# A change to a kernel

A Trainium2 kernel in raw Bass for eight cores. Each change is traced through the code before it is run; then its result is given, and at the end why.

## The inputs

The reference program's inputs, by name, type and shape, before any split over the cores:

~~~text
x: float32 [16, 1024, 256]
adj: float32 [16, 1024, 1024]
nodemask: int32 [16, 1024]
L0_gnn_W: float32 [256, 256]
L0_gnn_a1: float32 [256]
L0_gnn_a2: float32 [256]
L0_gnn_g1: float32 [1024]
L0_gnn_b1: float32 [1024]
L0_gnn_g2: float32 [1024]
L0_gnn_b2: float32 [1024]
L0_gnn_g3: float32 [256]
L0_gnn_b3: float32 [256]
L1_gnn_eps: float32 [1]
L1_gnn_W1: float32 [256, 512]
L1_gnn_b1: float32 [512]
L1_gnn_W2: float32 [512, 256]
L1_gnn_b2: float32 [256]
L2_gnn_W: float32 [256, 256]
L3_gnn_weight: float32 [256, 256]
L3_gnn_bias: float32 [256]
~~~

## The kernel

This version passes the check below. Parts that the changes do not touch are left out, as marked.

~~~python
import math
from contextlib import ExitStack
import concourse.bass as bass
from concourse import mybir
ACT = mybir.ActivationFunctionType
ALU = mybir.AluOpType
F32 = mybir.dt.float32
F16 = mybir.dt.float16
BF16 = mybir.dt.bfloat16
I32 = mybir.dt.int32
AX = mybir.AxisListType.X
P = 128
CORES = 8
# ... lines 14 to 21 left out
        self.B, self.N, self.D = x.shape
        self.H = w1.shape[1]
        self.T = self.N // P
# ... lines 25 to 52 left out
def nodes_block(nc, S, x, wt, w, a12, keep, wh_dram, wh_stored):
    B, N, D, T, KD = S.B, S.N, S.D, S.T, S.KD
# ... lines 55 to 58 left out
    with ExitStack() as ctx:
        sb = lambda name, shape, dt: ctx.enter_context(nc.sbuf_tensor(name, shape, dt))
        ps = lambda name, shape, dt: ctx.enter_context(nc.psum_tensor(name, shape, dt))
        sem = lambda name: ctx.enter_context(nc.semaphore(name))
# ... lines 63 to 91 left out
        h_ready, h_turned, hth_ready, htl_ready = sem("a_h_ready"), sem("a_h_turned"), sem("a_hth_ready"), sem("a_htl_ready")
# ... lines 93 to 97 left out
        nodes = lambda k: slice(k * N // 2, (k + 1) * N // 2)
# ... lines 99 to 104 left out
        def _(e):
# ... lines 106 to 113 left out
            for i in range(-2, B):
                if i + 2 + XS < B:
                    e.wait_ge(h_ready, (i + 3) * T)
# ... lines 117 to 122 left out
        def _(e):
# ... lines 124 to 132 left out
            for b in range(B):
                e.wait_ge(ln_var, b + 1)
                after(e, h_ready, (b - 1) * T)
                e.tensor_tensor(rstd[:, b % 2, :], ve[:], keep["minus_half"][:, 0:T], ALU.pow).then_inc(ln_rstd, 1)
        @block.vector
        def _(e):
            def shifts(b):
                e.wait_ge(ln_rstd, b + 1)
                after(e, h_ready, (b - 1) * T)
# ... lines 142 to 150 left out
            def wh_low(b, g):
# ... lines 152 to 155 left out
                parts, whole = tiles_of(whs, b, g, True)
                e.tensor_tensor(parts[:, :, 1, :], whole, parts[:, :, 0, :], ALU.subtract).then_inc(low_done, 1)
# ... lines 158 to 178 left out
            for c, col in enumerate((keep["ecol"], keep["fcol"])):
                e.tensor_tensor(col[:].rearrange("p t b -> p b t"), ef_ps[:, :, :, c], ef_low[:, :, :, c], ALU.add)
        @block.scalar
        def _(e):
            def h_values(b, tiles):
# ... lines 184 to 186 left out
                for t in tiles:
                    e.activation(h[:, t, :], xin[b % XS][:, t, :], ACT.Relu, bias=shift[:, b % 2, t:t + 1],
                                 scale=rstd[:, b % 2, t:t + 1]).then_inc(h_ready, 1)
# ... lines 190 to 195 left out
            def take(b, g):
# ... lines 197 to 202 left out
                if g in LOW:
                    parts, whole = tiles_of(whs if b else wh, b, g, True)
                    e.activation(parts[:, :, 0, :] if b else parts, whole, ACT.Copy).then_inc(high_done, 1)
# ... lines 206 to 216 left out
        def _(e):
# ... lines 218 to 224 left out
            def turn(b, k):
                e.wait_ge(h_ready, (b + 1) * T)
# ... lines 227 to 231 left out
            def products(dst, parts):
                for n, (ht, part) in enumerate(parts):
                    mm = e.matmul(dst[:, 0:part.shape[-1]], ht, part, start=(n == 0), stop=(n == len(parts) - 1), skip_group_check=True)
                return mm
            def ef(b):
                for t in range(T):
                    tile = slice(t * P, (t + 1) * P)
                    mm = products(ef_ps[:, b, t, :], [part for k in range(KD) for part in (
                        (hth[b % 2][:, k, tile], u_parts[:, k, :]), (htl[b % 2][:, k, tile], u_parts[:, k, 0:2]))])
                mm.then_inc(ef_graphs, 1)
            def wh_pairs(b, gs):
                for g in gs:
                    if b * G + g >= BANKS:
                        after_pair(e, *divmod(b * G + g - BANKS, G))
                    for t in (g, g + G):
                        hi, lo = (part[b % 2][:, :, t * P:(t + 1) * P] for part in (hth, htl))
                        mm = products(bank_of(b, g)[:, t // G, :], [part for k in range(KD) for part in (
# ... lines 249 to 267 left out
def tables_block(nc, S, vecs, keep, ahead, first_logits, wh_stored, wh_dram, e_dram, tau_dram, adj_t):
    B, N, T = S.B, S.N, S.T
# ... lines 270 to 272 left out
    with ExitStack() as ctx:
        sb = lambda name, shape, dt: ctx.enter_context(nc.sbuf_tensor(name, shape, dt))
        ps = lambda name, shape, dt: ctx.enter_context(nc.psum_tensor(name, shape, dt))
        sem = lambda name: ctx.enter_context(nc.semaphore(name))
# ... lines 277 to 290 left out
        D = sb("b_D", [P, T, B], F32)
# ... lines 292 to 334 left out
        def _(e):
# ... lines 336 to 350 left out
            for stored in wh_stored:
                e.wait_ge(stored, 16 * (B // 2))
# ... lines 353 to 402 left out
        def _(e):
            for b in range(B):
                e.wait_ge(tau_loaded[b % TAUS], (b // TAUS + 1) * 16)
                for k, t in enumerate(SIGNED):
# ... lines 407 to 416 left out
        def _(e):
# ... lines 418 to 470 left out
            parts = [put(e.tensor_copy(cell(k), src)) for k, c, src in srcs]
            lefts = []
            for (k, c, src), part in zip(srcs, parts):
                need(part)
# ... lines 475 to 489 left out
            parts = [put(e.tensor_copy(cell(k + 1), left[:, c])) for k, c, src in srcs]
# ... lines 491 to 495 left out
            for (k, c, src), part in zip(srcs, parts):
                need(part)
# ... lines 498 to 507 left out
            e.tensor_scalar(mom[:, SIGNED.start:SIGNED.stop:SIGNED.step, :, 0:7], mom[:, SIGNED.start:SIGNED.stop:SIGNED.step, :, 0:7],
# ... lines 509 to 540 left out
            for b in range(B):
                e.wait_ge(tau_loaded[b % TAUS], (b // TAUS + 1) * 16)
                for k, t in enumerate(COMPARED):
# ... lines 544 to 650 left out
def attend_block(nc, S, keep, ahead, first_logits, wh_dram, e_dram, z_dram, g3b3, early, x, adj_t, weights):
    B, N, D, T, KD, OWN = S.B, S.N, S.D, S.T, S.KD, S.OWN
# ... lines 653 to 657 left out
    with ExitStack() as ctx:
        sb = lambda name, shape, dt: ctx.enter_context(nc.sbuf_tensor(name, shape, dt))
        ps = lambda name, shape, dt: ctx.enter_context(nc.psum_tensor(name, shape, dt))
        sem = lambda name: ctx.enter_context(nc.semaphore(name))
# ... lines 662 to 705 left out
        half = lambda h: slice(h * HALF, (h + 1) * HALF)
        here = lambda b: 0 <= b < B
        @block.sync
        def _(e):
# ... lines 710 to 717 left out
            for g in range(TILES):
# ... lines 719 to 731 left out
                if t == 5 and FIRST_EARLY <= b < FIRST_EARLY + 4:
                    q, h = divmod(b - FIRST_EARLY, 2)
                    part = slice(h * T // 2, (h + 1) * T // 2)
                    e.dma_start(early["zx"][q][:, part, :],
                                x[q].rearrange("(t p) d -> p t d", p=P)[:, part, :]).then_inc(early_loaded, 16)
# ... lines 737 to 750 left out
            def add(b, t):
                if here(b):
                    add_prob(e, b, t)
# ... lines 754 to 765 left out
        def _(e):
            def products(b, t):
# ... lines 768 to 776 left out
                for o in range(KD):
                    if t == 0:
                        after(e, u_taken, (b - 1) * KD + o + 1)
                    own = slice(o * P, (o + 1) * P)
# ... lines 781 to 786 left out
                    for n, (w, p, h) in enumerate(terms):
# ... lines 788 to 990 left out
            def add(b, t):
                if here(b):
                    add_prob(e, b, t)
# ... lines 994 to 1151 left out
def layers_block(nc, S, x, adj, adj_t, mask, b1c, b2r, b3r, eps, keep, ahead, early, out):
    B, N, D, T, KD, H, KH = S.OWN, S.N, S.D, S.T, S.KD, S.H, S.KH
# ... lines 1154 to 1174 left out
    for q in range(2):
        order += [("sup", q, g) for g in range(2)] + [("out", q, 0)]
        order += turned_in(3, 1) if q == 0 else []
        order += [("out", q, 1)]
    place = {key: n for n, key in enumerate(order)}
    with ExitStack() as ctx:
        sb = lambda name, shape, dt: ctx.enter_context(nc.sbuf_tensor(name, shape, dt))
        ps = lambda name, shape, dt: ctx.enter_context(nc.psum_tensor(name, shape, dt))
        sem = lambda name: ctx.enter_context(nc.semaphore(name))
        ident, ident16, norm3 = keep["ident"], keep["ident16"], keep["norm3"]
        two = lambda name, shape, dt: [sb(f"d_{name}{q}", shape, dt) for q in range(2)]
        xs = [ahead["wh"][0], early["x1"]]
        adjt, y, own = early["adjt"], early["y"], early["own"]
        hh, hl = two("hh", [P, T, D], F16), two("hl", [P, T, D], F16)
        hth = [ahead["wh"][1][:].rearrange("p t d -> p (t d)").bitcast(F16).rearrange("p (q k n) -> p q k n", q=2, k=KD)[:, q] for q in range(2)]
        htl = [ahead["eb"][q][:].bitcast(F16).rearrange("p (k n) -> p k n", k=KD) for q in range(2)]
        zx = early["zx"]
        zparts = [zx[q][:].rearrange("p t d -> p (t d)").bitcast(F16).rearrange("p (c k n) -> p c k n", c=2, k=KD) for q in range(2)]
        zh, zl = [v[:, 0] for v in zparts], [v[:, 1] for v in zparts]
        hidh, hidl = two("hidh", [P, KH, N], F16), two("hidl", [P, KH, N], F16)
        in_f32 = lambda buf: buf[:].rearrange("p f n -> p (f n)").bitcast(F32).rearrange("p (k n) -> p k n", k=KD)
        elu, up = [in_f32(hidh[q]) for q in range(2)], [in_f32(hidl[q]) for q in range(2)]
        suph = [hidh[q][:].rearrange("p f n -> p (f n)")[:, 0:T * D].rearrange("p (t d) -> p t d", t=T) for q in range(2)]
        supl = [hidl[q][:].rearrange("p f n -> p (f n)")[:, 0:T * D].rearrange("p (t d) -> p t d", t=T) for q in range(2)]
        kept, neg = two("kept", [P, N], BF16), two("neg", [P, N], BF16)
        maski = sb("d_maski", [P, N], I32)
        z, tmp = (own[q][:].rearrange("p k n -> p (k n)").rearrange("p (t d) -> p t d", t=T) for q in range(2))
        hid32 = tmp.rearrange("p t d -> p (t d)").rearrange("p (a n) -> p a n", a=2)
        adjr = ahead["adjr"]
        h32 = {(1, 0): z, (1, 1): z, (2, 0): z, (2, 1): tmp, (3, 0): tmp, (3, 1): tmp}
        normed = lambda layer, q: (zx if layer == 1 else xs)[q]
        pth, ptl = sb("d_pth", [P, 2, T, P], F16), sb("d_ptl", [P, 2, T, P], F16)
        w1h, w1l = sb("d_w1h", [P, KD, H], F16), sb("d_w1l", [P, KD, H], F16)
        w2h, w2l = sb("d_w2h", [P, KH, D], F16), sb("d_w2l", [P, KH, D], F16)
        wlh, wll = sb("d_wlh", [P, KD, D], F16), sb("d_wll", [P, KD, D], F16)
        w3h, w3l = sb("d_w3h", [P, KD, D], F16), sb("d_w3l", [P, KD, D], F16)
        b1 = sb("d_b1", [P, KH], F32)
        bias = sb("d_bias", [P, 2, D], F32)
        wide_bias = lambda n: bias[:, n, :].unsqueeze(1).to_broadcast([P, T, D])
        eps1 = sb("d_eps1", [P, 1], F32)
        diah, dial = sb("d_diah", [P, P], F16), sb("d_dial", [P, P], F16)
        st, small, sums = sb("d_st", [P, T, 6], F32), sb("d_small", [P, 4, T], F32), sb("d_sums", [P, T], F32)
        ve, rstd, shift = (sb(f"d_{n}", [P, T], F32) for n in ("ve", "rstd", "shift"))
        rowmax, negmax = sb("d_rowmax", [P, 2], F32), sb("d_negmax", [P, 2], F32)
        rowsum, rinv = sb("d_rowsum", [P, 4], F32), sb("d_rinv", [P, 4], F32)
        bank = [ps(f"d_bank{k}", [P, N], F32) for k in range(BANKS)]
        dia32 = keep["C"][:].rearrange("p t b -> p (t b)")
        w_hi, w_lo, setup = sem("d_w_hi"), sem("d_w_lo"), sem("d_setup")
        consts_loaded, bias_added = sem("d_consts_loaded"), sem("d_bias_added")
        norm_exp, norm_up, elu_up = sem("d_norm_exp"), sem("d_norm_up"), sem("d_elu_up")
        x_moved = sem("d_x_moved")
        adjt_loaded = [[sem(f"d_adjt_loaded{q}{h}") for h in range(2)] for q in range(2)]
        row_loaded = [sem(f"d_row_loaded{k}") for k in range(RING)]
        row_kept = sem("d_row_kept")
        mask_loaded, neg_ready, kept_ready = sem("d_mask_loaded"), sem("d_neg_ready"), sem("d_kept_ready")
        ln_stats, ln_small, ln_var = sem("d_ln_stats"), sem("d_ln_small"), sem("d_ln_var")
        ln_rstd, ln_shift = sem("d_ln_rstd"), sem("d_ln_shift")
        h_ready, hh_ready, hl_ready = sem("d_h_ready"), sem("d_hh_ready"), sem("d_hl_ready")
        bank_full, bank_free = sem("d_bank_full"), sem("d_bank_free")
        hi_done = sem("d_hi_done")
        first_ends, first_var, first_rstd, first_shift, first_hh = (
            sem(f"d_first_{n}") for n in ("ends", "var", "rstd", "shift", "hh"))
        hid32_done, hidh_done = sem("d_hid32_done"), sem("d_hidh_done")
# ... lines 1238 to 1243 stand in the diff
        free = lambda key: place[key] + 1 + BANKS
        hi = lambda key: highs.index(key) + 1
        tile = lambda key: bank[place[key] % BANKS]
        ln = lambda layer, q: 2 * (layer - 1) + q
        sims = lambda q, s: q * T + s
        @block.sync
        def _(e):
            for dst, src in ((b1[:], b1c), (eps1[:], eps.partition_broadcast(P)), (bias[:, 0, :], b2r[0].partition_broadcast(P)),
                             (bias[:, 1, :], b3r[0].partition_broadcast(P))):
                e.dma_start(dst, src).then_inc(consts_loaded, 16)
            def load_row(g):
                q, s = g // T, g % T
                e.dma_start(adjr[:, g % RING, :], adj[q, s * P:(s + 1) * P, :]).then_inc(row_loaded[g % RING], 16)
            for g in range(RING):
                load_row(g)
            for q in range(2):
                after(e, neg_ready, q)
                e.dma_start(maski[:], mask[q].partition_broadcast(P)).then_inc(mask_loaded, 16)
            for g in range(RING, 2 * T):
                p = g - RING
                e.wait_ge(bank_free, free(("sim", p // T, p % T)))
# ... lines 1265 to 1274 stand in the diff
                part = slice(h * (N // 2), (h + 1) * (N // 2))
                rows = adj_t[q].rearrange("(t p) n -> p t n", p=P)
                e.dma_start(adjt[q][:, tiles, part], rows[:, tiles, part]).then_inc(adjt_loaded[q][h], 16)
            def rstds(n):
                e.wait_ge(ln_var, n + 1)
# ... lines 1280 to 1286 stand in the diff
                for s in range(first, past):
                    g = q * T + s
                    e.wait_ge(row_loaded[g % RING], 16 * (g // RING + 1))
                    row = adjr[:, g % RING, :]
                    e.tensor_tensor(row, row, kept[q][:], ALU.mult).then_inc(row_kept, 1)
            for q in range(2):
                for h in range(2):
                    load_adjt(q, h, slice(T - 1, T))
            for h in range(2):
                mine = slice(h * T // 2, (h + 1) * T // 2)
                e.wait_ge(first_var, h + 1)
                e.tensor_tensor(rstd[:, mine], ve[:, mine], keep["minus_half"][:, mine], ALU.pow).then_inc(first_rstd, 1)
            rstds(ln(1, 1))
            rstds(ln(2, 0))
            mask_rows(0, 0, 6)
            rstds(ln(2, 1))
            mask_rows(0, 6, T)
            mask_rows(1, 0, 6)
            rstds(ln(3, 0))
            mask_rows(1, 6, T)
            add_bias3(0)
            rstds(ln(3, 1))
            add_bias3(1)
        @block.tensor
        def _(e):
            def into(key):
                e.wait_ge(bank_free, place[key] + 1)
                return tile(key)
            def products(dst, parts, last):
                for n, (a, m) in enumerate(parts):
                    mm = e.matmul(dst, a, m, start=(n == 0), stop=(n == len(parts) - 1))
                if last:
                    mm.then_inc(bank_full, 1)
            def add_products(dst, parts, first=False, last=False):
                for n, (a, m) in enumerate(parts):
                    mm = e.matmul(dst, a, m, start=(first and n == 0), stop=(last and n == len(parts) - 1), skip_group_check=True)
                return mm
            halves = [slice(h * 512, (h + 1) * 512) for h in range(N // 512)]
            cut = lambda n: slice(n * P, (n + 1) * P)
            def by_columns(keys, parts, ready):
                for step in range(2):
                    e.wait_ge(*ready[step])
                    for key in keys:
                        dst = tile(key) if step else into(key)
                        for half in halves:
# ... lines 1332 to 1347 stand in the diff
                    dst = into(("up", 0, g))
                    for k in range(KD):
                        e.wait_ge(elu_up, KD * g + k + 1)
                        for t in range(T // 2):
                            mm = e.transpose(dst[:, t * D + k * P:t * D + (k + 1) * P], elu[0][:, k, cut(g * T // 2 + t)], ident[:])
                    mm.then_inc(bank_full, 1)
            def ups(q):
                for k in range(KD):
                    e.wait_ge(elu_up, 2 * KD + k + 1)
                    for g in range(2):
                        dst = tile(("up", q, g)) if k else into(("up", q, g))
                        for t in range(T // 2):
                            mm = e.transpose(dst[:, t * D + k * P:t * D + (k + 1) * P], elu[q][:, k, cut(g * T // 2 + t)], ident[:])
                        if k == KD - 1:
                            mm.then_inc(bank_full, 1)
            def turns(q, layer):
                for name, src, ready in (("hi", hh[q], hh_ready), ("lo", hl[q], hl_ready)):
                    dst = into((f"{name}{layer}", q, 0))
                    dst = dst[:].bitcast(F16).rearrange("p (k n) -> p k n", k=KD)
                    e.wait_ge(ready, ln(layer, q) + 1)
                    for k in range(KD):
                        for t in range(T):
                            mm = e.transpose(dst[:, k, cut(t)], src[:, t, cut(k)], ident16[:])
                    mm.then_inc(bank_full, 1)
            def mlp(key, step, t):
                fs = (KH - 1,) if step else range(KH - 1)
                return [(a[key[1]][:, f, cut(t)], w[:, f, :]) for f in fs for a, w in ((hidh, w2h), (hidh, w2l), (hidl, w2h))]
            def values(q, r):
                dst = into(("pv", q, r))
                e.wait_ge(bank_free, free(("turn", q, r)))
                products(dst[:, 0:D], [(a[:, r % 2, t, :], m[q][:, t, :]) for t in range(T)
                                       for a, m in ((pth, hh), (pth, hl), (ptl, hh))], True)
            def aggregate_first():
                rows = [into(("agg", 0, d)) for d in range(KD)]
                for g in range(2):
                    e.wait_ge(first_hh, g + 1)
                    for d in range(KD):
                        for h, half in enumerate(halves):
                            if g == 0 and d == 0:
                                e.wait_ge(adjt_loaded[0][h], 16)
                            for t in range(g * T // 2, (g + 1) * T // 2):
                                e.matmul(rows[d][:, half], hh[0][:, t, cut(d)], adjt[0][:, t, half], skip_group_check=True,
                                         start=(t == 0), stop=False)
                ups(1)
                e.wait_ge(setup, 4)
                for d in range(KD):
                    for t in range(T):
                        for dia in (diah, dial):
                            e.matmul(rows[d][:, cut(t)], hh[0][:, t, cut(d)], dia[:], start=False, stop=False, skip_group_check=True)
                e.wait_ge(hl_ready, ln(1, 0) + 1)
                for d in range(KD):
                    for h, half in enumerate(halves):
                        for t in range(T):
                            e.matmul(rows[d][:, half], hl[0][:, t, cut(d)], adjt[0][:, t, half], skip_group_check=True,
                                     start=False, stop=False)
                    for t in range(T):
                        mm = e.matmul(rows[d][:, cut(t)], hl[0][:, t, cut(d)], diah[:], start=False, stop=(t % (T // 2) == T // 2 - 1),
                                      skip_group_check=True)
                    mm.then_inc(bank_full, 1)
            def layer1(q):
                if q == 0:
                    aggregate_first()
                for d in range(KD if q else 0):
                    key = ("agg", q, d)
                    dst = into(key)
                    for a, ready, dias in ((hh[q], hh_ready, (diah, dial)), (hl[q], hl_ready, (diah,))):
                        if d == 0:
                            e.wait_ge(ready, ln(1, q) + 1)
                        for h, half in enumerate(halves):
# ... lines 1417 to 1423 left out
                                    mm = e.matmul(dst[:, cut(t)], a[:, t, cut(d)], dia[:], start=False,
                                                  stop=(a is hl[q] and t == (h + 1) * T // 2 - 1), skip_group_check=True)
                    mm.then_inc(bank_full, 1)
                e.wait_ge(w_lo, 1)
                def hid(key, step, half):
                    return [(w[:, step, cut(key[2])], m[q][:, step, half]) for w, m in ((w1h, zh), (w1l, zh), (w1h, zl))]
                by_columns([("hid", q, f) for f in range(2)], hid,
                           [(bank_free, free(("agg", q, 0))), (bank_free, free(("agg", q, 1)))])
                for f in range(2, KH):
                    key = ("hid", q, f)
                    dst = into(key)
                    for h, half in enumerate(halves):
                        products(dst[:, half], hid(key, 0, half) + hid(key, 1, half), h == len(halves) - 1)
                if q == 1:
                    turns(0, 2)
                e.wait_ge(w_lo, 2)
                by_rows([("mlp", q, 0)], mlp, [(bank_free, free(("hid", q, KH - 2))), (bank_free, free(("hid", q, KH - 1)))])
                if q == 0:
                    by_rows([("mlp", 0, 1)], mlp, [None, None])
            def layer2(q):
                e.wait_ge(bank_free, free(("lo2", q, 0)))
                e.wait_ge(w_lo, 3)
                for d in range(KD):
                    dst = into(("int", q, d))
                    for h, half in enumerate(halves):
                        products(dst[:, half], [(w[:, k, cut(d)], m[q][:, k, half]) for k in range(KD)
                                                for w, m in ((wlh, hth), (wlh, htl), (wll, hth))], h == len(halves) - 1)
                def sim(key, step, half):
                    return [(a[q][:, step, cut(key[2])], m[q][:, step, half])
                            for a, m in ((zh, hth), (zh, htl), (zl, hth))]
                by_columns([("sim", q, s) for s in range(2)], sim,
                           [(bank_free, free(("int", q, 0))), (bank_free, free(("int", q, 1)))])
                for s in range(2, T + 3):
                    if s < T:
                        key = ("sim", q, s)
                        dst = into(key)
                        for h, half in enumerate(halves):
                            products(dst[:, half], sim(key, 0, half) + sim(key, 1, half), h == len(halves) - 1)
                    if s == COVER_AT and q == 0:
                        by_rows([COVER[0]], mlp, [None, None])
                    elif s == COVER_AT:
                        values(0, T - 1)
                    if s <= T + 1:
                        r = s - 2
                        dst = into(("turn", q, r))
                        e.wait_ge(prob_done, sims(q, r) + 1)
                        for t in range(T):
                            mm = e.transpose(dst[:, cut(t)], y[:, r % 2, cut(t)], ident[:])
                        mm.then_inc(bank_full, 1)
                    if s == T + 1:
                        turns(*((1, 2), (0, 3))[q])
                    if s >= 3 and ("pv", q, s - 3) not in COVER:
                        values(q, s - 3)
            def layer3(q):
                e.wait_ge(bank_free, free(("lo3", q, 0)))
                e.wait_ge(w_lo, 4)
                for g in range(2):
                    dst = into(("sup", q, g))
                    for t in range(T // 2):
                        products(dst[:, t * D:(t + 1) * D],
                                 [(a[q][:, k, cut(g * T // 2 + t)], w[:, k, :]) for k in range(KD)
                                  for a, w in ((hth, w3h), (hth, w3l), (htl, w3h))], t == T // 2 - 1)
                def outs(key, step, t):
                    return [(adjt[q][:, m, cut(t)], sp[:, m, :]) for m in range(step * T // 2, (step + 1) * T // 2)
# ... lines 1488 to 1495 stand in the diff
                    layer(q)
        @block.scalar
        def _(e):
            def exps(q):
                for k in range(KD):
                    e.activation(elu[q][:, k, :], own[q][:, k, :], ACT.Exp, bias=norm3[:, 1, k:k + 1],
                                 scale=norm3[:, 0, k:k + 1]).then_inc(norm_exp, 1)
            def first_exps():
                for half in (slice(0, N // 2), slice(N // 2, N)):
                    for k in range(KD):
                        e.activation(elu[0][:, k, half], own[0][:, k, half], ACT.Exp, bias=norm3[:, 1, k:k + 1],
                                     scale=norm3[:, 0, k:k + 1]).then_inc(norm_exp, 1)
            def first_h():
                for h in range(2):
                    e.wait_ge(first_shift, h + 1)
                    for t in range(h * T // 2, (h + 1) * T // 2):
                        last = e.activation(hh[0][:, t, :], zx[0][:, t, :], ACT.Relu, bias=shift[:, t:t + 1], scale=rstd[:, t:t + 1])
                    last.then_inc(first_hh, 1)
                for t in range(T):
                    e.activation(z[:, t, :], zx[0][:, t, :], ACT.Relu, bias=shift[:, t:t + 1], scale=rstd[:, t:t + 1]).then_inc(h_ready, 1)
            def h_values(layer, q):
                n = ln(layer, q)
                if (layer, q) in ((1, 1), (2, 0)):
                    e.wait_ge(hl_ready, n)
                e.wait_ge(ln_shift, n + 1)
                for t in range(T):
                    e.activation(h32[layer, q][:, t, :], normed(layer, q)[:, t, :], ACT.Relu, bias=shift[:, t:t + 1],
                                 scale=rstd[:, t:t + 1]).then_inc(h_ready, 1)
            def h_high(layer, q):
                n = ln(layer, q)
                e.wait_ge(h_ready, n * T + T)
                e.activation(hh[q][:], h32[layer, q], ACT.Copy).then_inc(hh_ready, 1)
            def high(key, dst, src):
                e.wait_ge(bank_full, full(key))
                e.activation(dst, src, ACT.Copy).then_inc(hi_done, 1)
            def turned(q, layer):
                key = (f"hi{layer}", q, 0)
                high(key, hth[q], tile(key)[:].bitcast(F16).rearrange("p (k n) -> p k n", k=KD))
            def layer1(q):
                n, m = ((1, 1), (2, 0))[q]
                e.wait_ge(x_moved, q + 1)
                high(("agg", q, 0), zh[q][:, 0, :], tile(("agg", q, 0))[:])
                if q == 1:
                    h_values(n, m)
                high(("agg", q, 1), zh[q][:, 1, :], tile(("agg", q, 1))[:])
                if q == 0:
                    h_values(n, m)
                else:
                    h_high(n, m)
                for f in range(KH):
                    key = ("hid", q, f)
                    e.wait_ge(bank_full, full(key))
                    if f >= 2 or q == 1:
                        e.wait_ge(bank_free, free(("hid", q, f - 2) if f >= 2 else ("hid", 0, f + 2)))
                    else:
                        e.wait_ge(hl_ready, ln(1, 0) + 1)
                    e.activation(hid32[:, f % 2, :], tile(key)[:], ACT.Relu, bias=b1[:, f:f + 1]).then_inc(hid32_done, 1)
                    if (q, f) == (0, 1):
                        h_high(n, m)
                if q == 1:
                    turned(0, 2)
            def layer2(q):
                n, m = ((2, 1), (3, 0))[q]
# ... lines 1559 to 1591 left out
        def _(e):
# ... lines 1593 to 1602 left out
            def elu_part(q, k, part, n):
                e.tensor_scalar(up[q][:, k, part], own[q][:, k, part], norm3[:, 0, k:k + 1], norm3[:, 2, k:k + 1],
# ... lines 1605 to 1607 left out
                e.scalar_tensor_tensor(elu[q][:, k, part], elu[q][:, k, part], 1.0, up[q][:, k, part],
                                       ALU.min, ALU.max).then_inc(elu_up, 1)
            def first_half_stats(g):
                mine = slice(g * T // 2, (g + 1) * T // 2)
# ... lines 1612 to 1624 left out
            def first_shifts(g):
                mine = slice(g * T // 2, (g + 1) * T // 2)
# ... lines 1627 to 1633 left out
            def first_stats(q):
                for g in range(2):
                    first_x(q, g)
                for g in range(2):
                    e.wait_ge(bank_free, free(("up", q, g)))
                    stats_part(1, q, range(g * T // 2, (g + 1) * T // 2))
            def stats(layer, q):
                row_stats(e, ln(layer, q), T, D, lambda t: normed(layer, q)[:, t, :], st, small, sums, ve,
                          (ln_stats, ln_small, ln_var))
            def stats_part(layer, q, rows):
                for t in rows:
                    e.bn_stats(st[:, t, :], normed(layer, q)[:, t, :]).then_inc(ln_stats, 1)
                if rows[-1] == T - 1:
                    row_stats_end(e, ln(layer, q), T, D, st, small, sums, ve, (ln_stats, ln_small, ln_var))
            def shifts(layer, q):
                n = ln(layer, q)
                e.wait_ge(ln_rstd, n + 1)
                e.scalar_tensor_tensor(shift[:], sums[:], -0.5, rstd[:], ALU.mult, ALU.mult).then_inc(ln_shift, 1)
            def h_low(layer, q):
                e.wait_ge(hh_ready, ln(layer, q) + 1)
                e.tensor_tensor(hl[q][:], h32[layer, q], hh[q][:], ALU.subtract).then_inc(hl_ready, 1)
            def low(key, dst, src, high):
                e.wait_ge(hi_done, hi(key))
                e.tensor_tensor(dst, src, high, ALU.subtract).then_inc(bank_free, 1)
            def z_low(key):
                name, q, d = key
                low(key, zl[q][:, d, :], tile(key)[:], zh[q][:, d, :])
            def hidden_low(q, f):
                n = q * KH + f
                e.wait_ge(hid32_done, n + 1)
                e.tensor_copy(hidh[q][:, f, :], hid32[:, f % 2, :]).then_inc(hidh_done, 1)
                e.wait_ge(hidh_done, n + 1)
                e.tensor_tensor(hidl[q][:, f, :], hid32[:, f % 2, :], hidh[q][:, f, :], ALU.subtract).then_inc(bank_free, 1)
            def sup_low(q, g):
                key = ("sup", q, g)
                part = slice(g * T // 2, (g + 1) * T // 2)
                low(key, supl[q][:, part, :], tile(key)[:].rearrange("p (t d) -> p t d", d=D), suph[q][:, part, :])
            def inverse(q, r):
                e.wait_ge(prob_done, sims(q, r) + 1)
                e.reciprocal(rinv[:, r % 4:r % 4 + 1], rowsum[:, r % 4:r % 4 + 1]).then_inc(rinv_done, 1)
            def turned(q, layer):
                key = (f"lo{layer}", q, 0)
                e.wait_ge(hi_done, hi((f"hi{layer}", q, 0)))
                e.wait_ge(bank_full, full(key))
                e.tensor_copy(htl[q], tile(key)[:].bitcast(F16).rearrange("p (k n) -> p k n", k=KD)).then_inc(bank_free, 2)
            def add(key, q, g):
                e.wait_ge(bank_full, full(key))
                if key[0] == "out":
                    e.wait_ge(bias_added, q + 1)
                rows = xs[q][:, g * T // 2:(g + 1) * T // 2, :]
                e.tensor_tensor(rows, tile(key)[:].rearrange("p (t d) -> p t d", d=D), rows, ALU.add).then_inc(bank_free, 1)
            def masks(q):
                e.wait_ge(mask_loaded, q * 16 + 16)
                e.tensor_scalar(neg[q][:], maski[:], 0, NEG, ALU.is_equal, ALU.mult).then_inc(neg_ready, 1)
                e.wait_ge(neg_ready, q + 1)
                e.tensor_scalar(kept[q][:], neg[q][:], 0.0, None, ALU.is_equal).then_inc(kept_ready, 1)
            def move_x(q):
                e.wait_ge(bank_free, free(("up", q, 1)))
                e.tensor_tensor(xs[q][:], zx[q][:], wide_bias(0), ALU.add).then_inc(x_moved, 1)
            def layer1(q):
                norm = ((1, 1), (2, 0))[q]
                if q == 1:
                    stats(2, 0)
                z_low(("agg", q, 0))
# ... lines 1698 to 1704 stand in the diff
                    hidden_low(q, f)
                if q == 0:
                    h_low(1, 1)
                    move_x(1)
# ... lines 1709 to 1714 stand in the diff
                    e.wait_ge(bank_free, free(("mlp", 0, 1)))
            def values(q, r):
                e.wait_ge(rinv_done, sims(q, r) + 1)
                e.wait_ge(bank_full, full(("pv", q, r)))
                e.scalar_tensor_tensor(xs[q][:, r, :], tile(("pv", q, r))[:, 0:D], rinv[:, r % 4:r % 4 + 1],
                                       xs[q][:, r, :], ALU.mult, ALU.add).then_inc(bank_free, 1)
            def layer2(q):
                norm = ((2, 1), (3, 0))[q]
                for d in range(KD):
                    z_low(("int", q, d))
                for s in range(T + 3):
                    if s < T:
                        key = ("sim", q, s)
                        n = sims(q, s)
                        e.wait_ge(bank_full, full(key))
                        e.wait_ge(row_kept, n + 1)
                        if s >= 2:
                            e.wait_ge(bank_full, full(("turn", q, s - 2)))
                        e.tensor_tensor(y[:, s % 2, :], tile(key)[:], adjr[:, (q * T + s) % RING, :], ALU.mult).then_inc(bank_free, 1)
                        e.wait_ge(bank_free, free(key))
                        if s >= 2:
                            inverse(q, s - 2)
                        e.tensor_tensor_reduce(y[:, s % 2, :], y[:, s % 2, :], neg[q][:], 1.0, -BIG,
                                               ALU.add, ALU.max, rowmax[:, s % 2:s % 2 + 1]).then_inc(max_found, 1)
                        e.wait_ge(max_found, n + 1)
                        e.tensor_scalar(negmax[:, s % 2:s % 2 + 1], rowmax[:, s % 2:s % 2 + 1], -1.0, None,
                                        ALU.mult).then_inc(max_done, 1)
                    if s == COVER_AT:
                        if q == 0:
                            add(COVER[0], 1, 1)
                        else:
                            values(0, T - 1)
                        e.wait_ge(bank_free, free(COVER[q]))
                    if 2 <= s <= T + 1:
                        r = s - 2
                        if s >= T:
                            inverse(q, r)
                        key = ("turn", q, r)
                        low(key, ptl[:, r % 2], tile(key)[:].rearrange("p (t n) -> p t n", t=T), pth[:, r % 2])
                    if s == T + 1:
                        turned(*((1, 2), (0, 3))[q])
                    if s >= 3 and ("pv", q, s - 3) not in COVER:
                        values(q, s - 3)
                    if 3 <= s < 5:
                        stats_part(*norm, range((s - 3) * 4, (s - 2) * 4))
                    if s == 5:
                        shifts(*norm)
                    if s == 7:
                        h_low(*norm)
                if q == 1:
                    e.wait_ge(bank_free, free(("pv", 1, T - 1)))
            def layer3(q):
                if q == 0:
                    stats(3, 1)
                    sup_low(q, 0)
                    shifts(3, 1)
                    sup_low(q, 1)
                    h_low(3, 1)
                    add(("out", 0, 0), 0, 0)
                    turned(1, 3)
                    add(("out", 0, 1), 0, 1)
# ... lines 1776 to 1783 stand in the diff
                    split(e, h[:], l[:], early["weights"][n], (w_hi, n + 1), w_lo)
            def first_low():
                e.wait_ge(first_hh, 2)
                e.wait_ge(h_ready, T)
                e.tensor_tensor(hl[0][:], z, hh[0][:], ALU.subtract).then_inc(hl_ready, 1)
                e.sem_inc(hh_ready, 1)
            for g in range(2):
                for k in range(KD):
                    elu_part(0, k, slice(g * N // 2, (g + 1) * N // 2), KD * g + k)
            first_x(0, 0)
            first_half_stats(0)
            first_x(0, 1)
            first_shifts(0)
            first_half_stats(1)
            identity_parts()
            first_shifts(1)
            e.sem_inc(ln_small, 5)
            e.sem_inc(ln_var, 1)
            e.sem_inc(ln_rstd, 1)
            e.sem_inc(ln_shift, 1)
            for k in range(KD):
                elu_part(1, k, slice(0, N), 2 * KD + k)
            weight_parts((0,))
            first_low()
            move_x(0)
            first_stats(1)
            for layer in (layer1, layer2, layer3):
                for q in range(2):
                    layer(q)
def graph_layers(nc, x, adj, adj_t, mask, wt, w, a12, vecs, g3b3, w1, w2, wl2, w3, b1c, b2r, b3r, eps, out):
    S = Shapes(x, w1)
    B, N, D, T, KD = S.B, S.N, S.D, S.T, S.KD
    dram = lambda name, shape, dt: nc.dram_tensor(name, shape, dt, kind="Internal").ap()
    wh_dram = dram("wh_dram", [B, P, T, D], F32)
    e_dram = dram("e_dram", [P, P], F32)
    tau_dram = dram("tau_dram", [P, P], F32)
    z_dram = dram("z_dram", [B, T, P], F32)
    with ExitStack() as ctx:
        sb = lambda name, shape, dt: ctx.enter_context(nc.sbuf_tensor(name, shape, dt))
        wh_stored = [ctx.enter_context(nc.semaphore(f"wh_stored{q}")) for q in range(2)]
        keep = {
            "ident": sb("ident", [P, P], F32),
            "ident16": sb("ident16", [P, P], F16),
            "ones": sb("ones", [P, P], F32),
            "minus_half": sb("minus_half", [P, T], F32),
            "norm3": sb("norm3", [P, 3, KD], F32),
            "rA": sb("relu_scale", [P, T], F32),
            "sg": sb("bend_sign", [P, T], F32),
            "rC": sb("relu_bias", [P, T, B], F32),
            "al": sb("line_scale", [P, T, B], F32),
            "shift": sb("exp_bias", [P, T, B], F32),
        }
        ahead = {
            "eb": [sb(f"eb{q}", [P, N], F32) for q in range(2)],
            "wh": [sb(f"wh{q}", [P, T, D], F32) for q in range(2)],
            "adjr": sb("adjr", [P, ADJ, N], F32),
            "e_loaded": [ctx.enter_context(nc.semaphore(f"e_loaded{q}")) for q in range(2)],
            "wh_loaded": [ctx.enter_context(nc.semaphore(f"wh_loaded{q}")) for q in range(2)],
            "adj_loaded": [ctx.enter_context(nc.semaphore(f"adj_loaded{k}")) for k in range(ADJ)],
        }
        keep["ecol"] = sb("ecol", [P, T, B], F32)
        keep["fcol"] = sb("fcol", [P, T, B], F32)
        keep["C"] = sb("att_shift", [P, T, B], F32)
# ... lines 1847 to 1866 left out
def kernel(**inputs):
# ... lines 1868 to 1896 left out
    def of_core(c):
        each = {k: np.roll(arrays[k], -c * own, axis=0) for k in rotated}
        each.update({k: arrays[k][c * own:(c + 1) * own] for k in mine})
        return {k: np.ascontiguousarray(each.get(k, arrays[k])) for k in arrays}
# ... lines 1901 to 1904 left out
    result = run_bass_kernel_spmd(nc, cores, core_ids=list(range(CORES)))
    return np.concatenate([result.results[c]["out"] for c in range(CORES)], axis=0)
~~~

## The check

Each version is built for the chip and then run in the instruction-level simulator with its race detector on. The run must end, and the outputs must be finite and agree with the reference within bounds. A version can fail by a data race, a semaphore race, a deadlock, NaN or inf, wrong values, a read of memory that it has not written, or a refusal by the build. The simulator fills memory that was never written with NaN and refuses most reads of bytes that still belong to an earlier tile. The race detector takes semaphore waits and drains, with what follows from them, as order. Queue order serves between TensorE's matmuls and transposes, except in the row-tile case below; on another engine it does not order a compute instruction's write after an earlier compute instruction's read, whatever the distance. It also counts as data races, when nothing orders them, two engines on one PSUM bank and 32-partition quadrant, reads included; two matmuls from different row tiles of one tiling mode into one bank and quadrant; and two Pool instructions in which different Q7 cores both read or both write the same 16 partitions, the cores being counted from each operand's start partition. A wait on an engine's compute instruction covers its earlier compute instructions. Most reads of SBUF or PSUM bytes last written under another tensor's name are refused, padding included.

## Change 1, to the kernel above

~~~diff
--- before.py
+++ after.py
@@ -1238,6 +1238,8 @@
         max_found = sem("d_max_found")
         max_done, prob_done, rinv_done = sem("d_max_done"), sem("d_prob_done"), sem("d_rinv_done")
         stored = sem("d_stored")
+        last_rows, last_added = sem("d_last_rows"), sem("d_last_added")
+        LAST = (slice(T // 2, T - 2), slice(T - 2, T))
         block = ctx.enter_context(nc.Block())
         highs = [key for key in order if key[0] in ("agg", "hi2", "int", "turn", "hi3", "sup")]
         full = lambda key: place[key] + 1
@@ -1265,10 +1267,13 @@
                 load_row(g)
             for q in range(2):
                 result = out[q].rearrange("(t p) d -> p t d", p=P)
-                for g, part in enumerate((slice(0, T // 2), slice(T // 2, T))):
+                for g, part in enumerate((slice(0, T // 2), slice(T // 2, T))[:2 - q]):
                     e.wait_ge(bank_free, free(("out", q, g)))
                     e.dma_start(result[:, part, :], xs[q][:, part, :]).then_inc(stored, 16)
-            e.wait_ge(stored, 16 * 4)
+            for n, part in enumerate(LAST):
+                e.wait_ge(last_added, n + 1)
+                e.dma_start(result[:, part, :], xs[1][:, part, :]).then_inc(stored, 16)
+            e.wait_ge(stored, 16 * (3 + len(LAST)))
         @block.gpsimd
         def _(e):
             def load_adjt(q, h, tiles):
@@ -1280,7 +1285,7 @@
                 after(e, h_ready, n * T)
                 e.tensor_tensor(rstd[:], ve[:], keep["minus_half"][:, 0:T], ALU.pow).then_inc(ln_rstd, 1)
             def add_bias3(q):
-                e.wait_ge(h_ready, (ln(3, q) + 1) * T)
+                e.wait_ge(hl_ready, ln(3, q) + 1)
                 e.tensor_tensor(xs[q][:], xs[q][:], wide_bias(1), ALU.add).then_inc(bias_added, 1)
             def mask_rows(q, first, past):
                 e.wait_ge(kept_ready, q + 1)
@@ -1332,16 +1337,18 @@
                             mm = add_products(dst[:, half], parts(key, step, half), first=(step == 0), last=(step == 1))
                         if step == 1:
                             mm.then_inc(bank_full, 1)
-            def by_rows(keys, parts, ready):
+            def by_rows(keys, parts, ready, steps=(0, 1), each=None):
                 per_bank = 512 // D
-                for step in range(2):
+                for step in steps:
                     e.wait_ge(*ready[step]) if ready[step] else None
                     for key in keys:
                         dst = tile(key) if step else into(key)
                         for t in range(T // 2):
                             mm = add_products(dst[:, t * D:(t + 1) * D], parts(key, step, key[2] * T // 2 + t),
                                               first=(step == 0 and t % per_bank == 0), last=(step == 1))
-                        if step == 1:
+                            if each and step == 1:
+                                mm.then_inc(each, 1)
+                        if step == 1 and not each:
                             mm.then_inc(bank_full, 1)
             def first_ups():
                 for g in range(2):
@@ -1488,8 +1495,11 @@
                             for sp in (suph[q], supl[q])]
                 by_rows([("out", q, 0)], outs, [(bank_free, free(("sup", q, 0))), (bank_free, free(("sup", q, 1)))])
                 if q == 0:
+                    by_rows([("out", 0, 1)], outs, [None, None], steps=(0,))
                     turns(1, 3)
-                by_rows([("out", q, 1)], outs, [None, None])
+                    by_rows([("out", 0, 1)], outs, [None, None], steps=(1,))
+                else:
+                    by_rows([("out", 1, 1)], outs, [None, None], each=last_rows)
             first_ups()
             for layer in (layer1, layer2, layer3):
                 for q in range(2):
@@ -1698,7 +1708,7 @@
                 shifts(*norm)
                 z_low(("agg", q, 1))
                 if q == 0:
-                    weight_parts((1, 2, 3))
+                    weight_parts((1,))
                 if q == 1:
                     h_low(2, 0)
                 for f in range(KH):
@@ -1709,6 +1719,8 @@
                 else:
                     turned(0, 2)
                 masks(q)
+                if q == 0:
+                    weight_parts((2, 3))
                 for g in range(2 - q):
                     add(("mlp", q, g), q, g)
                 if q == 0:
@@ -1776,8 +1788,12 @@
                 else:
                     for g in range(2):
                         sup_low(q, g)
-                    for g in range(2):
-                        add(("out", 1, g), 1, g)
+                    add(("out", 1, 0), 1, 0)
+                    sums1 = tile(("out", 1, 1))[:].rearrange("p (t d) -> p t d", d=D)
+                    for part in LAST:
+                        e.wait_ge(last_rows, part.stop - T // 2)
+                        e.tensor_tensor(xs[1][:, part, :], sums1[:, part.start - T // 2:part.stop - T // 2, :], xs[1][:, part, :],
+                                        ALU.add).then_inc(last_added, 1)
             def weight_parts(ns):
                 for n in ns:
                     h, l = ((w1h, w1l), (w2h, w2l), (wlh, wll), (w3h, w3l))[n]
~~~

### Trace

1. Hunks, in order.
 a. New semaphores `last_rows` and `last_added`, and `LAST`, two slices of the second half of the T rows.
 b. Sync: the stores for q=1 lose g=1; two stores gated by `last_added` replace it; the final `stored` total changes.
 c. Pool: `add_bias3` waits on `hl_ready` instead of `h_ready`; buffer `xs[q]`.
 d. `by_rows` gains `steps` and `each`.
 e. Tensor `layer3`: step 0 of `("out",0,1)` moves ahead of `turns(1, 3)`; `("out",1,1)` signals `last_rows` instead of `bank_full`.
 f. Vector `layer1(0)`: `weight_parts((2, 3))` moves behind `masks(0)`.
 g. Vector `layer3(1)`: the last add becomes two adds that increment `last_added`, not `bank_free`.

2. Sizes. `hid32` views T·D as 2·N, and `up` packs T/2·D = N. With T = N/128 this gives D = 256 and KD = 2. `dia32` views T·B as 128 columns. The 512-wide halves, the split `range((s - 3) * 4, ...)` over s=3,4 and `mask_rows(0, 6, T)` fit N = 1024, T = 8, B = 16, OWN = 2. Each `bank` is then 4 KiB, two physical PSUM banks, and four of them fill the 16 KiB, so BANKS = 4. `LAST` = rows 4–5 and 6–7.

3. Bank numbering for q=0 in layer 3. Call the place of `("sup",0,0)` p. Then sup01 = p+1, out00 = p+2, hi3 = p+3, lo3 = p+4, out01 = p+5. Can the early `into(("out",0,1))` wait on something issued behind it?
 It waits for `bank_free` ≥ p+6. `free(("sup",0,1))` = p+1+1+4 = p+6, the value that step 1 of out00 has already waited for. So it passes at once. The tile is bank (p+5)%4 = (p+1)%4, formerly sup01, whose last reader is `sup_low(0,1)`, the instruction that raises the count to p+6. `low` waits for `hi_done`, so the Scalar read of that bank is earlier too. There is neither a stall nor a collision.

4. Do the transposes damage the open accumulation of out01? hi3 goes to bank (p+3)%4 and lo3 to p%4, while out01 sits in (p+1)%4. The Trainium skill's PSUM page says a 2-byte transpose clears the bits of its own bank; these are other banks. Step 0 set `start` at t=0 and t=2 (`per_bank` = 2), one for each 2 KiB bank, and step 1 has `first=False`. No start falls into the tile between the two calls, so step 1 adds to step 0's sums.

5. `bank_full` counts. `full` is place+1. The new issue order increments after out00 (p+3), hi3 (p+4), lo3 (p+5) and out01 step 1 (p+6). Step 0 alone increments nothing, since the inc is under `if step == 1 and not each`. Vector's order `add(out00)`, `turned(1,3)`, `add(out01)` matches this. Step 1 has `ready` None, but its `suph`/`supl` rows 4–7 were covered by out00's wait for p+6. `turns(1,3)` waits only for `hh_ready`/`hl_ready` 6, and `h_low(3,1)` needs neither half of out01. This closes.

6. `("out",1,1)` with `each`. Step 0 writes all four row tiles; step 1 goes t=0..3, and the last matmul of each t increments `last_rows`: 1, 2, 3, 4. Vector waits for `part.stop - 4` = 2, then 4. At 2, rows 0 and 1 of the tile are complete: bytes 0–2047 of each partition, the first physical bank. TensorE goes on with t=2 and 3, bytes 2048–4095, the second bank. Is this a read beside a write in one bank? No: the boundary at 2·256·4 = 2048 is the bank boundary, and after t=1 no matmul touches the first bank. The second add waits for 4, after which TensorE has nothing left. The skill's TensorE page states that matmuls complete in program order, so each count covers step 0's writes as well.

7. Operands of the two adds: `sums1[:, 0:2, :]` and `[:, 2:4, :]` are [128, 2, 256] in PSUM, `xs[1][:, 4:6, :]` and `[:, 6:8, :]` match them in SBUF. There is one PSUM input, and the SBUF output coincides exactly with the SBUF input. The removed `add` also waited for `bias_added` 2; `add(("out", 1, 0), 1, 0)` just before waits for it on the same queue, and Pool's bias add covers all of `xs[1]`. That guard survives.

8. Does anything printed still need the lost increments of `bank_full` and `bank_free`? `("out",1,1)` is the last key of `order`, so no later `into` depends on it. Sync's only wait on its `free` was g=1 of q=1, now cut by `[:2 - q]`, which gives two stores for q=0 and one for q=1. No waiter is stranded.

9. Sync after the loop: `result` still holds `out[1]`. `last_added` ≥ 1 stores rows 4–5, ≥ 2 stores rows 6–7; the adds increment in that order on one engine. The store of rows 4–5 may overlap the add of rows 6–7, but the bytes differ. Total stores 2+1+2 = 5, and the wait is 16·(3+2) = 80, the full count, so no partial completion of a shared DMA semaphore is relied on.

10. `add_bias3` on `hl_ready`. Increments: `first_low` 1, then (1,1) 2, (2,0) 3, (2,1) 4, (3,0) 5, (3,1) 6. The waits are ln+1 = 5 and 6. Does the new wait still protect Scalar's reads of `xs[q]` in `h_values`? `h_low` waits for `hh_ready` ln+1, raised by `h_high` after `e.wait_ge(h_ready, n * T + T)`. So `hl_ready` implies everything the old wait gave, and also covers Vector's earlier statistics and `values` writes on `xs[q]`. The order is stronger, not weaker.

11. Could that stronger wait close a cycle? Pool runs `rstds(4)`, `mask_rows(1,6,T)`, `add_bias3(0)`, `rstds(5)`, `add_bias3(1)`. For value 5, Vector's `h_low(3,0)` at s=7 of `layer2(1)` needs `rstds(4)` and rows masked up to 7, all ahead in Pool's queue. `rstds(5)` needs `stats(3,1)`, which Vector issues first in `layer3(0)`, before it waits for `bias_added`. For value 6, `h_low(3,1)` needs `rstds(5)`, which is ahead, and it precedes `add(("out",0,0))`, which needs only bias 1. Every arrow points backwards in a queue, so no cycle forms.

12. `weight_parts` order stays 0, 1, 2, 3, so `(w_hi, n + 1)` and the `w_lo` counts keep their meaning. Tensor needs `w_lo` 2 in `layer1(0)`, met by part 1 before the hidden loop. `w_lo` 3 and 4 are waited for in `layer2` and `layer3`; Vector reaches parts 2 and 3 after `masks(0)`, whose `mask_loaded` 16 depends on a Sync DMA with no such dependency. No deadlock follows.

13. Did the removed `w_hi` waits order anything else on Vector? Part 1's wait stays directly behind `z_low(("agg", 0, 1))`; only work on the weight buffers themselves lay between it and the later waits. The sources `early["weights"][2]` and `[3]` are now read later. No printed line of this block writes them under that name; their allocation is left out. In the old order Scalar's writes of `hid32` were already unordered with these reads, which argues against overlap there.

14. Weighing. Accumulation across the split, bank counts, the new store total, the bias order and the weight order all close. The riskiest new access is Vector's read of rows 0–1 of out11 while TensorE writes rows 2–3; `last_rows` ≥ 2 with the 2048-byte boundary closes it. What remains is the unprinted allocation of the weights. The forecast is a pass.

Verdict before the run: it passes the check (chance of passing: 92 in 100).

### Result

The version passed the check. It also gave the right result on a Trainium2 chip.

## Why change 1 passed

A near version failed with a data race:

~~~text
PsumBankConflict: PSUM bank conflict (core 0): DVE READ(d_bank3) and the earlier PE WRITE(d_bank3) both use PSUM bank 7, partitions 0-31, and nothing orders them: the earlier instruction is PE instruction #5179 and engine DVE is only synchronized with PE instructions through #5171.
Prior Instruction I-10688 :  PE Matmult out=[dt.float32@d_bank3_set+768:[[1024, 128], [1, 256]]] in=[dt.float16@d_hidl1_set+1792:[[4096, 128], [1, 256]], dt.float16@d_adjt1_set+8064:[[8192, 128], [1, 128]]] start_tensor_calc=False stop_tensor_calc=True tile_size=(128, 128) tile_position=(0, 0)  update:S[d_last_rows]++1
[cut]
~~~

From that version to this one:

~~~diff
--- before.py
+++ after.py
@@ -1240,5 +1240,5 @@
         stored = sem("d_stored")
         last_rows, last_added = sem("d_last_rows"), sem("d_last_added")
-        LAST = (slice(T // 2, T - 1), slice(T - 1, T))
+        LAST = (slice(T // 2, T - 2), slice(T - 2, T))
         block = ctx.enter_context(nc.Block())
         highs = [key for key in order if key[0] in ("agg", "hi2", "int", "turn", "hi3", "sup")]
~~~

The easiest place to break was Vector's first partial add of `("out", 1, 1)`, which runs while TensorE still accumulates the rest of the tile. The code puts four row tiles of 256 fp32 in a 4 KiB `bank` tensor, so each 2 KiB PSUM bank holds two. `LAST = (slice(T // 2, T - 2), slice(T - 2, T))` cuts exactly there: the first add waits for `last_rows` 2 and reads elements 0–511, while TensorE then writes only elements 512–1023. The second waits for 4, when no matmul is left.

The near version cut at `T - 1`. Its first add waited for 3 and read elements 0–767, reaching into the second bank, while the t=3 matmuls were still writing element 768 onwards. The message fits: the write starts at `d_bank3_set+768`, in PSUM bank 7. Each row tile takes eight step-1 matmuls (four `m`, two parts), so #5171 ends t=2 and #5179 ends t=3. The DVE instruction is not named; it is likely that first add.

The deciding rule is stated by the check and the message, and by the Trainium skill's PSUM page: two engines on one bank and quadrant need an order even when the bytes differ.

The trace in hindsight. The forecast was right. Step 6 decided it, with the 2048-byte boundary and the counts 2 and 4.

Step 5 has a false sentence. Step 5 says "`turns(1,3)` waits only for `hh_ready`/`hl_ready` 6". It also calls `into` twice, which waits for `bank_free` p+4 and p+5; both were met when out00's step 1 waited for p+6, so its conclusion stands.

The other counts recompute: five stores give 80, and `hl_ready` is 5 and 6.

Step 13 rested on the left-out allocation of `early["weights"]`; the pass settles that doubt for this version.

To carry over. When an evacuation of a PSUM tile is split so that it overlaps the remaining matmuls, check that the cut falls on a 2 KiB bank boundary, because a semaphore that covers only the bytes read does not keep the engines off one bank.
